# A change to a kernel

A Trainium2 kernel in raw Bass. Each change is traced through the code before it is run; then its result is given, and at the end why.

## The inputs

The reference program's inputs, by name, type and shape:

~~~text
x: float32 [1250, 768]
src: int32 [20000]
dst: int32 [20000]
L0_gnn_norm_g: float32 [768]
L0_gnn_norm_b: float32 [768]
L0_gnn_W1: float32 [768, 768]
L0_gnn_a_src1: float32 [4, 192]
L0_gnn_a_dst1: float32 [4, 192]
L0_gnn_b1: float32 [768]
L0_gnn_W2: float32 [768, 192]
L0_gnn_a_src2: float32 [2, 96]
L0_gnn_a_dst2: float32 [2, 96]
L0_gnn_b2: float32 [192]
L0_gnn_Wu: float32 [960, 768]
L0_gnn_bu: float32 [768]
L0_mix_w_qkv: float32 [768, 2304]
L0_mix_w_proj: float32 [768, 768]
L0_mix_b_proj: float32 [768]
L0_ffn_router_w: float32 [768, 8]
L0_ffn_w_gate: float32 [8, 768, 768]
L0_ffn_w_up: float32 [8, 768, 768]
L0_ffn_w_down: float32 [8, 768, 768]
L0_ffn_ws_gate: float32 [768, 384]
L0_ffn_ws_up: float32 [768, 384]
L0_ffn_ws_down: float32 [384, 768]
L0_ffn_sg_w: float32 [768, 1]
L0_ffn_sg_b: float32 [1]
~~~

## The kernel

This version passes the check below. Parts that the changes do not touch are left out, as marked.

~~~python
from contextlib import ExitStack
import concourse.bass as bass
from concourse import mybir
F32 = mybir.dt.float32
BF16 = mybir.dt.bfloat16
F16 = mybir.dt.float16
I32 = mybir.dt.int32
U32 = mybir.dt.uint32
U16 = mybir.dt.uint16
ALU = mybir.AluOpType
ACT = mybir.ActivationFunctionType
AX = mybir.AxisListType
# ... lines 13 to 16 left out
ARENA = 52900
SMALL = 3420
class Handoff:
    def __init__(self, ready, freed, slots, first=0):
        self.ready, self.freed, self.slots, self.first = ready, freed, slots, first
    def after(self, jobs):
        assert jobs % 2 == 0
        return Handoff(self.ready, self.freed, self.slots, self.first + jobs)
    def wait_free(self, pe, q):
        if q >= self.slots:
            p = self.first + q - self.slots
# ... lines 28 to 30 left out
    def wait_filled(self, eng, q):
        eng.wait_ge(self.ready, self.first + q + 1)
    def taken(self, ins, q):
        ins.then_inc(self.freed[q % 2], 1)
    def wait_all_taken(self, eng, n):
        eng.wait_ge(self.freed[0], (self.first + n) // 2)
        eng.wait_ge(self.freed[1], (self.first + n) // 2)
class Chain:
    def __init__(self, eng, sem):
        self.eng, self.sem, self.n = eng, sem, 0
# ... lines 41 to 44 left out
    def wait(self, but=0):
        if self.n > but:
# ... lines 47 to 53 stand in the diff
    T = N // NT
    E = src.shape[0]
    EC = E // T
    H1, C1 = a_src1.shape
    H2, C2 = a_src2.shape
    NH = 12
    DG = 3
    G = -(-N // DG)
    NBK = NT * DG
# ... lines 63 to 68 stand in the diff
    NTM = (2 * N + NE * (P - 1)) // P
    assert T * NT == N and T * EC == E and T <= P and G <= 512 and NTM % 2 == 1
    NG = [(i * G, min(G, N - i * G)) for i in range(DG)]
    with ExitStack() as ctx:
        def sem(name):
            return ctx.enter_context(nc.semaphore(name))
        arena = ctx.enter_context(nc.sbuf_tensor("arena", [P, ARENA], F32))
        ps = [ctx.enter_context(nc.psum_tensor(f"bank{i}", [P, 512], F32)) for i in range(8)]
        def words(off, n, dt=F32):
            v = arena[:, off:off + n]
            return v if dt == F32 else v.bitcast(dt)
        small_at = [0]
        def small(n, dt=F32):
# ... lines 82 to 84 left out
            assert small_at[0] <= SMALL, small_at
# ... lines 86 to 95 left out
        later = small(EC, BF16)
# ... lines 97 to 107 left out
        s1 = small(NT * 8).rearrange("p (t h s a) -> p t h s a", t=NT, h=2, s=2)
# ... lines 109 to 114 left out
        s02 = small(2 * NT).rearrange("p (b t) -> p b t", b=2)
        rec = small(NT)
        slot_i = small(EC, I32)
        edge_v = small(EC, I32)
        bucket_row = small(NCH)
        offs_i = small(NCH, I32)
# ... lines 121 to 125 left out
        D0 = C0 + KD * N
        E0 = D0 + KD * N
        G0 = E0 + 776 * KD
# ... lines 129 to 134 stand in the diff
        mixed_dram = scratch("mixed_rows", [N, D], F32)
        xg_dram = scratch("expert_in", [NTM * P, D], F32)
        yg_dram = scratch("expert_out", [NTM * P, D], F32)
# ... lines 138 to 158 left out
        s_slot = sem("slots_ready")
        s_inval = sem("table_invalid")
        s_invmem = sem("invalid_words")
        s_scat = sem("edges_scattered")
        s_tabin = sem("table_in")
        s_wa = sem("wa_ready")
        s_h1ones = sem("h1_ones")
# ... lines 166 to 171 stand in the diff
        XT = Handoff(sem("banks_filled"), [sem("banks_taken_act"), sem("banks_taken_dve")], 4)
        HH = XT.after(4 * NT)
        xs = words(A0, NT * D).rearrange("p (t d) -> p t d", t=NT)
        rescale = words(B0, N).rearrange("p (t m) -> p t m", t=NT)
        var2 = words(B0 + N, NT)
        std2 = words(B0 + N + NT, NT)
        rstd2 = words(B0 + N + 2 * NT, NT)
        avec = words(F0 + 4 * C1, 2 * D)
        xnT = words(C0, KD * N).rearrange("p (k n) -> p k n", k=KD)
        xmT = words(D0, KD * N).rearrange("p (k n) -> p k n", k=KD)
        w1x = words(E0, 776 * KD).rearrange("p (k h n) -> p k h n", k=KD, h=2)
        h1 = words(F0, 772 * NT).rearrange("p (t h c) -> p t h c", t=NT, h=H1)
        ttr_junk = words(F0, 4 * C1).rearrange("p (b c) -> p b c", b=4)
        g = G0
        onehot = words(g, EC * NBK // 2, BF16).rearrange("p (c b) -> p c b", c=EC)
        g += EC * NBK // 2
        base0 = words(g, EC * NBK // 2, BF16).rearrange("p (c b) -> p c b", c=EC)
        g += EC * NBK // 2
        EC1 = EC - P
        base1 = words(g, EC1 * NBK // 2, BF16).rearrange("p (c b) -> p c b", c=EC1)
        g += EC1 * NBK // 2
        ef = words(g, 6 * EC).rearrange("p (i c) -> p i c", i=6)
        src_i, dst_i, src_f, dst_f, st_f, dg_f = [ef[:, i, :] for i in range(6)]
        g += 6 * EC
# ... lines 196 to 203 left out
        cmpb = words(g, NCH // 2, BF16)
        g += NCH // 2
# ... lines 206 to 236 left out
        counts = counts_flat.rearrange("p (t n) -> p t n", t=NT)
# ... lines 238 to 281 left out
        s_mixout = [sem(f"mix_out{i}") for i in range(2)]
        m = A0 + CW16
        out1_at = m
        out1 = [words(m + h * NT * C1, NT * C1).rearrange("p (t c) -> p t c", t=NT) for h in range(H1)]
        m += H1 * NT * C1
        assert m <= F0
        m = C0
        mask = words(m, NT * N // 2, BF16).rearrange("p (t n) -> p t n", t=NT)
        m += NT * N // 2
        NPT = 3
        lat0 = m
        ptile = words(m, NPT * N).rearrange("p (b n) -> p b n", b=NPT)
        m += NPT * N
        ubuf = words(m, 2 * N).rearrange("p (b n) -> p b n", b=2)
        res0 = m
        m += 2 * N
        tbuf = words(m, 2 * N).rearrange("p (b n) -> p b n", b=2)
        m += 2 * N
        rowbuf = words(m, 3 * N).rearrange("p (b n) -> p b n", b=3)
# ... lines 301 to 313 stand in the diff
        m = F0 + NT * H2 * (C2 + 1)
        out2 = words(m, NT * H2 * C2).rearrange("p (t h c) -> p t h c", t=NT, h=H2)
        m += NT * H2 * C2
        out2T = words(m, H2 * N).rearrange("p (h n) -> p h n", h=H2)
        m += H2 * N
        assert m <= C0
        x2 = words(A0, NT * D).rearrange("p (t d) -> p t d", t=NT)
# ... lines 321 to 336 left out
        s_u = sem("head_u")
        s_t = sem("head_t")
# ... lines 339 to 342 left out
        s_hout = sem("head_out")
        s_h2ones = sem("h2_ones")
        OT = HH.after(2 * NT)
# ... lines 346 to 350 left out
        for first, H in ((0, H1), (H1, H2)):
# ... lines 352 to 354 left out
        def row_no(kind, n):
            return row_order.index((kind, n))
# ... lines 357 to 400 left out
        def route(n, dt=F32):
# ... lines 402 to 404 left out
            assert route_at[0] <= route1, (route_at, route1)
# ... lines 406 to 429 left out
        eend = route(1)
        ecmp = route(NTM, BF16)
# ... lines 432 to 443 stand in the diff
        s_lg = sem("logits_psum")
        s_lgsb = sem("logits_sb")
# ... lines 446 to 497 left out
        def ffn_sync(sp):
            sp.wait_ge(s_hout, NT * (H1 + H2))
# ... lines 500 to 505 left out
            sp.wait_ge(s_zero, 16 * NTM)
# ... lines 507 to 510 left out
            sp.wait_ge(s_fin_taken, 2 * NT)
# ... lines 512 to 524 left out
        def ffn_pool(pool):
# ... lines 526 to 532 left out
            pool.wait_ge(s_zero, 16 * NTM)
# ... lines 534 to 540 left out
            pool.wait_ge(s_yout[0], 16 * (NTM // 2 + 1))
            pool.wait_ge(s_yout[1], 16 * (NTM // 2))
# ... lines 543 to 548 left out
        def ffn_pe(pe):
            pe.wait_ge(s_fin_taken, 2 * NT)
# ... lines 551 to 614 left out
            tp.matmul(ps[7][0:1, 0:NTM], ones_b[0:NE, 0:1], ecmp[0:NE, 0:NTM], start=True, stop=True).then_inc(s_bk, 1)
# ... lines 616 to 678 left out
        def ffn_act(act):
            act.wait_ge(s_stats, 3)
            sc.activation(std[0:T], mv[0:T, :, 1], ACT.Sqrt, bias=epst[0:T]).then_inc(s_std, 1)
# ... lines 682 to 688 left out
            sc.activation(ex2[0:T], ex2[0:T], ACT.Exp).then_inc(s_exout, 1)
            act.wait_ge(s_sgb, 16)
            sc.activation(alpha[0:T], lg[0:T, :, NE], ACT.Sigmoid, bias=sgb[0:T]).then_inc(s_exout, 1)
            def shared_silu(t):
# ... lines 693 to 695 left out
                sc.activation(sg_s[0:T, t % 2], ps[2 * (t % 2)][0:T, 0:HS], ACT.Silu).then_inc(s_ssil, 1)
            def shared_hT(t):
# ... lines 698 to 700 left out
                sc.activation(sg_hT[:, t % 2].rearrange("p k n -> p (k n)"), ps[4 + t % 2][:, 0:KS * T], ACT.Copy).then_inc(s_shTs, 1)
# ... lines 702 to 715 left out
            def tile(j, b):
# ... lines 717 to 719 left out
                for i in range(2):
                    act.wait_ge(s_g, 2 * j + 1 + i)
                    sc.activation(gs[:, b, i * 384:(i + 1) * 384], ps[i][:, 0:384], ACT.Silu).then_inc(s_silu, 1)
# ... lines 723 to 727 left out
                sc.activation(yb[:, b, 0:384], ps[4][:, 0:384], ACT.Copy).then_inc(s_ya, 1)
# ... lines 729 to 736 left out
        def ffn_dve(dve, step, norm_stats):
            stt = dv.scalar_tensor_tensor
            dve.wait_ge(s_fin_taken, 2 * NT)
            norm_stats(x2).then_inc(s_stats, 1)
# ... lines 741 to 752 left out
            dve.wait_ge(s_zero, 16 * NTM)
# ... lines 754 to 781 left out
            dv.tensor_scalar(ecmp[0:NE, 0:NTM], iota[0:NE, 0:NTM], eend[0:NE], None, ALU.is_ge).then_inc(s_cmp, 1)
# ... lines 783 to 793 left out
            dv.tensor_scalar(etile_i[0:1], ps[7][0:1, 0:NTM], float(NE - 1), None, ALU.min).then_inc(s_et, 1)
# ... lines 795 to 815 left out
            def shared_out(t):
                for hf in range(2):
                    dve.wait_ge(s_sdn, 2 * t + hf + 1)
                    cols = x2[0:T, t, hf * 384:(hf + 1) * 384]
                    stt(out=cols, in0=ps[6 + hf][0:T, 0:384], scalar=alpha[0:T, t:t + 1], in1=cols,
# ... lines 821 to 844 left out
            for q in range(2 * NT):
                t, k = q // 2, q % 2
                dve.wait_ge(s_gath[q % NGB], 16 * (q // NGB + 1))
                if k:
# ... lines 849 to 854 stand in the diff
            sp.dma_start(dst_i.bitcast(I32)[0:T], dst.rearrange("(p c) -> p c", p=T)).then_inc(s_edges, 16)
            for g in range(5):
                rows_dma(sp, xs[0:T, 2 * g:2 * g + 2], x_rows[:, 2 * g:2 * g + 2], s_x[g])
            sp.dma_start(avec[:, 0:D], a_src1.rearrange("h c -> (h c)").partition_broadcast(P)).then_inc(s_avec, 16)
# ... lines 859 to 864 stand in the diff
            sp.dma_start(wq[:, :, :], w_qkv[:, 0:D].rearrange("(k p) n -> p k n", p=P)).then_inc(s_wq, 16)
            sp.wait_ge(s_slot, 1)
# ... lines 867 to 869 left out
            sp.wait_ge(s_scat, 16 * EC)
# ... lines 871 to 879 left out
            sp.wait_ge(s_den, KD * DG)
            load_wout(1)
            sp.wait_ge(s_mixT, KD * DG)
            sp.dma_start(w2x[:, :, 0:192], W2.rearrange("(k p) n -> p k n", p=P)).then_inc(s_w2, 16)
            sp.dma_start(avec2[:, 0:192], a_src2.rearrange("h c -> (h c)").partition_broadcast(P)).then_inc(s_w2, 16)
            sp.dma_start(avec2[:, 192:384], a_dst2.rearrange("h c -> (h c)").partition_broadcast(P)).then_inc(s_w2, 16)
            for q in range(2 * NT):
                hf, t = q // NT, q % NT
# ... lines 888 to 893 stand in the diff
                sp.wait_ge(s_mixout[i], 32 * NT)
            sp.wait_ge(s_ptused, NT * (H1 + H2))
            sp.wait_ge(s_t, NT * (H1 + H2))
            sp.wait_ge(s_e, NT * (H1 + H2))
            for t in range(NT):
                if t >= 2:
# ... lines 900 to 905 stand in the diff
            step = Chain(pool, s_pool)
# ... lines 907 to 922 left out
            pl.affine_select(out=later, in_=later, compare_op=ALU.is_ge, fill=0.0, base=-1,
                             pattern=[[1, EC]], channel_multiplier=-1).then_inc(s_const, 1)
# ... lines 925 to 930 left out
            pool.wait_ge(s_slot, 1)
# ... lines 932 to 937 stand in the diff
            def transposes(which):
# ... lines 939 to 971 left out
            def chunk_buckets():
                pe.wait_ge(s_cmp, 1)
                tp.matmul(ps[4][0:1, 64:64 + NCH], ones_b[0:NBK, 0:1], cmpb[0:NBK, 0:NCH], start=True, stop=True).then_inc(s_bk, 1)
# ... lines 975 to 980 left out
            for b in range(NBK):
                ins = tp.matmul(ps[5][0:EC1, b:b + 1], onehot[0:T, P:EC, b], ones_b[0:T, 0:1], start=True, stop=True)
# ... lines 983 to 986 left out
            for t in range(NT):
                for hf in range(2):
                    q = 2 * t + hf
                    HH.wait_free(pe, q)
# ... lines 991 to 993 left out
                    HH.filled(ins)
                if t == 0:
                    edge_counts()
                elif t == 1:
                    edge_starts()
                elif 2 * t - 3 <= RJ:
                    edge_rank(2 * t - 4)
# ... lines 1001 to 1006 stand in the diff
                pe.wait_ge(s_kfeat, 2 * t + 2)
# ... lines 1008 to 1014 left out
            for t in range(NT):
                for hf in range(2):
                    if t >= 1:
                        pe.wait_ge(s_kexp, 2 * (t - 1) + hf + 1)
                    for k in range(KD):
                        ins = tp.matmul(ps[hf][0:T, 0:384], xnT[:, k, t * T:(t + 1) * T],
                                        wkv[:, k, hf * 384:(hf + 1) * 384], start=(k == 0), stop=(k == KD - 1))
                    ins.then_inc(s_kready, 1)
                for hf in range(2):
                    if t >= 1:
                        pe.wait_ge(s_vsb, 2 * (t - 1) + hf + 1)
                    for k in range(KD):
                        ins = tp.matmul(ps[2 + hf][0:T, 0:384], xnT[:, k, t * T:(t + 1) * T],
# ... lines 1028 to 1033 left out
            steps = [(mb, i) for mb in range(KD) for i in range(DG)]
            def attend(s):
                mb, i = steps[s]
                n0, n = NG[i]
# ... lines 1038 to 1042 left out
            def chunk_products(i):
                for j in range(2 * i, min(2 * i + 2, NCH)):
                    pe.wait_ge(s_ohb, j + 1)
                    if j >= 2:
                        pe.wait_ge(s_acc, j - 1)
                    tp.matmul(ps[4 + j % 2][0:T, 0:G], ohs[:, j % 4, 0:T], ohd[:, j % 4, 0:G],
                              start=True, stop=True).then_inc(s_cps, 1)
            pe.wait_ge(s_kexp, 2 * NT)
            pe.wait_ge(s_vsb, 2 * NT)
            pair = 0
            for s, (mb, i) in enumerate(steps):
                n0, n = NG[i]
                if s >= 2:
                    pe.wait_ge(s_qexp, s - 1)
                for k in range(KD):
                    ins = tp.matmul(ps[s % 2][:, 0:n], wq[:, k, mb * P:(mb + 1) * P], xnT[:, k, n0:n0 + n],
                                    start=(k == 0), stop=(k == KD - 1))
# ... lines 1060 to 1074 stand in the diff
                if t == 0:
                    pe.wait_ge(s_wout[hf], 32)
                if q >= 2:
                    pe.wait_ge(s_mixrow, q - 1)
                for k in range(2 * KD):
                    lhs = (xnT if k < KD else mixT)[:, k % KD, t * T:(t + 1) * T]
# ... lines 1081 to 1090 stand in the diff
                pe.wait_ge(s_cf, st + 1)
                if st >= 2:
                    pe.wait_ge(s_mask, 3 * (st - 1))
                for dt in range(NT):
                    bank = ps[(st % 2) * 4 + dt // 4]
                    ins = tp.transpose(bank[0:T, (dt % 4) * T:(dt % 4 + 1) * T],
                                       tbuf[0:T, st % 2, dt * T:(dt + 1) * T], ident[0:T, 0:T])
                ins.then_inc(s_mskT, 1)
            pe.wait_ge(s_mask, 3 * NT)
            def row_to_banks(r):
                pe.wait_ge(s_diag, r + 1)
                for i in range(DG):
                    if r:
                        pe.wait_ge(s_row, 3 * (r - 1) + i + 1)
# ... lines 1105 to 1121 stand in the diff
                                            start=(st == 0 and dt % 2 == 0), stop=(st == NT - 1 and dt % 2 == 1),
# ... lines 1123 to 1128 stand in the diff
                    q = 2 * t + hf
                    OT.wait_free(pe, q)
                    c0 = hf * 384
                    for i in range(3):
                        c = c0 + i * P
                        if c // C1 == (c + P - 1) // C1:
                            ins = tp.transpose(ps[q % 4][:, i * T:(i + 1) * T],
                                               out1[c // C1][0:T, t, c % C1:c % C1 + P], ident[0:T, 0:T])
                        else:
                            a, n = c // C1, C1 - c % C1
                            tp.matmul(ps[q % 4][0:n, i * T:(i + 1) * T], out1[a][0:T, t, c % C1:C1], ident[0:T, 0:T],
                                      start=True, stop=True)
                            ins = tp.matmul(ps[q % 4][n:P, i * T:(i + 1) * T], out1[a + 1][0:T, t, 0:P - n],
# ... lines 1142 to 1145 left out
            for t in range(NT):
                H2H.wait_free(pe, t)
                for k in range(KD):
                    ins = tp.matmul(ps[t % 4][0:T, 0:196], out1T[:, k, t * T:(t + 1) * T], w2x[:, k, :],
                                    start=(k == 0), stop=(k == KD - 1))
                H2H.filled(ins)
# ... lines 1152 to 1157 stand in the diff
                for h in range(H2):
                    ins = tp.transpose(ps[t % 4][0:C2, h * T:(h + 1) * T], out2[0:T, t, h, :], ident[0:T, 0:T])
# ... lines 1160 to 1162 left out
            for t in range(NT):
                for hf in range(2):
                    q = 2 * t + hf
                    if q >= 2:
                        pe.wait_ge(s_fin_taken, q - 1)
                    for h in range(H2):
# ... lines 1169 to 1174 stand in the diff
            step = Chain(act, s_act)
            def take_xT(which):
                for t in range(NT):
                    q = (which * NT + t) * 2
                    XT.wait_filled(act, q)
                    if which == 0:
                        XT.taken(sc.activation(xnT[:, 0:3, t * T:(t + 1) * T],
                                               ps[q % 4][:, 0:3 * T].rearrange("p (k n) -> p k n", k=3), ACT.Copy), q)
                    else:
                        for i in range(3):
                            ins = sc.activation(xmT[:, i, t * T:(t + 1) * T], ps[q % 4][:, i * T:(i + 1) * T],
                                                ACT.Identity, scale=gcol[:, i:i + 1], bias=bcol[:, i:i + 1])
# ... lines 1187 to 1190 left out
            act.dma_start(b2col[0:C2], b2.rearrange("(h p) -> p h", p=C2), allow_slow_non_contiguous=True).then_inc(s_b2, 16)
            act.wait_ge(s_const, 10)
            for j in range(NTM):
                act.dma_start(xg_dram[j * P:(j + 1) * P], zeros).then_inc(s_zero, 16)
            act.wait_ge(s_stats, 1)
            sc.activation(std[0:T], mv[0:T, :, 1], ACT.Sqrt, bias=epst[0:T]).then_inc(s_std, 1)
            act.wait_ge(s_stats, 2)
            sc.activation(std2[0:T], var2[0:T], ACT.Sqrt, bias=epst[0:T]).then_inc(s_std, 1)
# ... lines 1199 to 1201 left out
            def take_h1(q):
                t = q // 2
                HH.wait_filled(act, q)
                sc.activation(h1[0:T, t, 0:2, 0:C1], ps[q % 4][0:T, 0:384].rearrange("p (h c) -> p h c", h=2), ACT.Copy)
                HH.taken(sc.activation(s1[0:T, t, 0].rearrange("p s a -> p (s a)"), ps[q % 4][0:T, 384:388], ACT.Copy), q)
# ... lines 1207 to 1212 stand in the diff
                    if 2 * t + hf >= 2:
                        act.wait_ge(s_kfeat, 2 * t + hf - 1)
                    sc.activation(ebuf[0:T, hf, 0:384], ps[hf][0:T, 0:384], ACT.Exp)
                    sc.activation(rbuf[0:T, hf, 0:384], ps[hf][0:T, 0:384], ACT.Relu).then_inc(s_kexp, 1)
            for s in range(KD * DG):
                n = NG[s % DG][1]
                act.wait_ge(s_qpsum, s + 1)
                act.wait_ge(s_kfeat, 2 * NT)
                if s >= 2:
# ... lines 1222 to 1227 stand in the diff
                elif st == 0:
                    act.wait_ge(s_mixrow, 2 * NT)
                    act.wait_ge(s_acc, NCH)
                sc.activation(tbuf[0:T, st % 2], counts[0:T, st, 0:N], ACT.Copy).then_inc(s_cf, 1)
            def copy_row(kind, n):
# ... lines 1233 to 1263 stand in the diff
                for i in range(3):
                    ins = sc.activation(out1T[:, i, t * T:(t + 1) * T], ps[q % 4][:, i * T:(i + 1) * T],
                                        ACT.Identity, bias=b1col[:, i:i + 1])
                OT.taken(ins, q)
            for t in range(0, NT, 2):
                H2H.wait_filled(act, t)
# ... lines 1270 to 1275 stand in the diff
                for h in range(H2):
# ... lines 1277 to 1282 stand in the diff
            step = Chain(dve, s_dve)
            stt = dv.scalar_tensor_tensor
# ... lines 1285 to 1291 left out
            for k in range(2, NT):
                step.wait()
                step(stt(out=st_f[0:T], in0=src_f[0:T], scalar=float(k * T), in1=st_f[0:T], op0=ALU.is_ge, op1=ALU.add))
            for k in range(2, DG):
                step.wait()
                step(stt(out=dg_f[0:T], in0=dst_f[0:T], scalar=float(k * G), in1=dg_f[0:T], op0=ALU.is_ge, op1=ALU.add))
            step.wait()
            step(stt(out=src_f[0:T], in0=st_f[0:T], scalar=-float(T), in1=src_f[0:T], op0=ALU.mult, op1=ALU.add))
            step(stt(out=dst_f[0:T], in0=dg_f[0:T], scalar=-float(G), in1=dst_f[0:T], op0=ALU.mult, op1=ALU.add))
            step(stt(out=st_f[0:T], in0=st_f[0:T], scalar=float(DG), in1=dg_f[0:T], op0=ALU.mult, op1=ALU.add))
            step.wait()
            step(stt(out=src_f[0:T], in0=src_f[0:T], scalar=float(SRS), in1=dst_f[0:T], op0=ALU.mult, op1=ALU.add))
            step.wait()
            dv.tensor_copy(edge_v[0:T], src_f[0:T])
            dv.tensor_tensor(onehot[0:T], iota[0:T, 0:NBK].unsqueeze(1).to_broadcast([T, EC, NBK]),
                             st_f[0:T].unsqueeze(2).to_broadcast([T, EC, NBK]), ALU.is_equal).then_inc(s_oh, 1)
# ... lines 1308 to 1348 left out
            for k in range(KD):
                for h in range(H1):
                    for s in range(2):
                        step.wait(but=3)
# ... lines 1353 to 1375 left out
            def bucket_starts():
# ... lines 1377 to 1380 left out
                dv.tensor_scalar(cmpb[0:NBK, 0:NCH], iota[0:NBK, 0:NCH], junk8[0:NBK, 0:1], None, ALU.is_ge).then_inc(s_cmp, 1)
            def edge_rank(j):
                dve.wait_ge(s_rank, j + 1)
                cs = slice(RC * j, RC * j + RC)
                step.wait(but=1)
# ... lines 1386 to 1390 left out
            def edge_slots():
# ... lines 1392 to 1397 left out
                stt(out=slot_i[0:T], in0=src_i.bitcast(I32)[0:T], scalar=float(NCH), in1=dst_i.bitcast(I32)[0:T],
                    op0=ALU.mult, op1=ALU.add).then_inc(s_slot, 1)
                dve.wait_ge(s_bk, 1)
                dv.tensor_scalar(offs_i[0:1], ps[4][0:1, 64:64 + NCH], float(NBK - 1), float(G), ALU.min, ALU.mult).then_inc(s_offs, 1)
            dve.wait_ge(s_wa, 1)
            dve.wait_ge(s_inval, 16)
            dv.memset(h1[0:T, :, :, C1:C1 + 1], 1.0).then_inc(s_h1ones, 1)
            def take_h1(t):
                q = 2 * t + 1
                HH.wait_filled(dve, q)
                dv.tensor_copy(h1[0:T, t, 2:4, 0:C1], ps[q % 4][0:T, 0:384].rearrange("p (h c) -> p h c", h=2))
                HH.taken(dv.tensor_copy(s1[0:T, t, 1].rearrange("p s a -> p (s a)"), ps[q % 4][0:T, 384:388]), q)
            edge_totals()
            for t in range(NT):
# ... lines 1412 to 1414 left out
                elif t == 1:
                    bucket_starts()
                elif 2 * t - 3 <= RJ:
                    edge_rank(2 * t - 4)
# ... lines 1419 to 1424 stand in the diff
            for t in range(NT):
                for hf in range(2):
# ... lines 1427 to 1429 left out
                    stt(out=kbuf[0:T, t % 2, hf * 384:(hf + 1) * 384], in0=ebuf[0:T, hf, 0:384], scalar=1.0,
# ... lines 1431 to 1450 left out
            def mix_out(s):
                mb, i = s // DG, s % DG
                n0, n = NG[i]
# ... lines 1454 to 1468 left out
            for t in range(NT):
                step(dv.tensor_copy(counts[0:T, t, t * T:(t + 1) * T], ident[0:T, 0:T]))
            step.wait()
            def onehots(j):
                if j >= NCH:
# ... lines 1474 to 1479 left out
            def count_pair(i):
                for j in range(2 * i, min(2 * i + 2, NCH)):
                    off = dve.value_load(offs_i[0:1, j:j + 1], min_val=0, max_val=(NBK - 1) * G)
                    o = counts_flat[0:T, bass.ds(off, G)]
                    dve.wait_ge(s_cps, j + 1)
                    if j:
                        dve.wait_ge(s_acc, j)
                    dv.tensor_tensor(o, o, ps[4 + j % 2][0:T, 0:G], ALU.add).then_inc(s_acc, 1)
                    onehots(j + 2)
            dve.wait_ge(s_offs, 1)
            onehots(0)
            onehots(1)
            pair = 0
            for s in range(KD * DG):
                n = NG[s % DG][1]
                dve.wait_ge(s_qexp, s + 1)
                if s >= 2:
# ... lines 1497 to 1514 stand in the diff
                if q >= 2:
                    dve.wait_ge(s_mixout[q % 2], 32 * (q // 2))
                dv.tensor_tensor(mrow[0:T, q % 2], ps[q % 2][0:T, 0:384],
# ... lines 1518 to 1523 stand in the diff
                for i, (a, n) in enumerate([(0, 4), (4, 4), (8, 2)]):
                    dv.tensor_scalar(mask[0:T, a:a + n, st * T:(st + 1) * T],
                                     ps[(st % 2) * 4 + i][0:T, 0:n * T].rearrange("p (d m) -> p d m", d=n), 0.0, MASKED,
                                     ALU.is_equal, ALU.mult).then_inc(s_mask, 1)
            dve.wait_ge(s_mask, 3 * NT)
            dve.wait_ge(s_w2, 48)
            for k in range(KD):
# ... lines 1531 to 1537 stand in the diff
            step.wait()
            dv.memset(junk8[:, 3:4], 0.0).then_inc(s_wa2, 1)
            dve.wait_ge(s_wa2, 1)
            def heads(H, C, first, score, dest):
                def diag(kind, n, col):
                    r = row_no(kind, n)
                    if r >= 2:
                        dve.wait_ge(s_rowps, 3 * (r - 1))
                    dv.tensor_tensor(diags[0:T, r % 2].rearrange("p (t m) -> p t m", t=NT),
                                     ident[0:T, 0:T].unsqueeze(1).to_broadcast([T, NT, T]),
                                     col.unsqueeze(2).to_broadcast([T, NT, T]), ALU.mult).then_inc(s_diag, 1)
# ... lines 1549 to 1556 stand in the diff
                    step.wait()
                    step(dv.tensor_tensor(zt[0:T], smax[0:T], sdst, ALU.add))
                    step(dv.tensor_scalar(s02[0:T, n % 2], ssrc, SLOPE, None, ALU.mult))
                    step.wait()
                    step(stt(out=mt[0:T], in0=zt[0:T], scalar=SLOPE, in1=zt[0:T], op0=ALU.mult, op1=ALU.max))
                    step.wait()
                    dve.wait_ge(s_diag, row_no("a", n))
                    step(dv.tensor_tensor(arow[0:T], sdst, mt[0:T], ALU.subtract))
                    step(stt(out=brow[0:T], in0=sdst, scalar=SLOPE, in1=mt[0:T], op0=ALU.mult, op1=ALU.subtract))
                    step.wait()
                    diag("a", n, arow[0:T])
                    diag("b", n, brow[0:T])
                def rows_out(n):
                    dve.wait_ge(s_ptused, NT * (n + 1))
                    if n == 0:
                        for i in range(2):
                            dve.wait_ge(s_mixout[i], 32 * NT)
                    else:
                        dve.wait_ge(s_hout, NT * n)
                    for b in range(NT // 2):
                        step(dv.reciprocal(rec[0:T, 2 * b:2 * b + 2],
                                           ps[3 + b][0:T, 0:2 * (C + 1)].rearrange("p (d c) -> p d c", d=2)[:, :, C]))
                    step.wait()
                    for dt in range(NT):
                        dv.tensor_scalar(dest(n - first, dt), ps[3 + dt // 2][0:T, (dt % 2) * (C + 1):(dt % 2) * (C + 1) + C],
                                         rec[0:T, dt:dt + 1], None, ALU.mult).then_inc(s_hout, 1)
                def weigh(n, st):
                    j = n * NT + st
# ... lines 1585 to 1587 left out
                    stt(out=ptile[0:T, j % NPT], in0=tbuf[0:T, j % 2], scalar=1.0, in1=counts[0:T, st, 0:N],
                        op0=ALU.min, op1=ALU.mult).then_inc(s_pt, 1)
# ... lines 1590 to 1602 stand in the diff
                        dve.wait_ge(s_u, j + 1)
                        if st == 0:
# ... lines 1605 to 1620 stand in the diff
                for i in range(3):
                    ins = dv.tensor_scalar(out1T[:, 3 + i, t * T:(t + 1) * T], ps[q % 4][:, i * T:(i + 1) * T],
                                           b1col[:, 3 + i:4 + i], None, ALU.add)
                OT.taken(ins, q)
            dv.memset(h2[0:T, :, :, C2:C2 + 1], 1.0).then_inc(s_h2ones, 1)
            for t in range(1, NT, 2):
                H2H.wait_filled(dve, t)
                dv.tensor_copy(h2[0:T, t, :, 0:C2], ps[t % 4][0:T, 0:192].rearrange("p (h c) -> p h c", h=2))
# ... lines 1629 to 1634 stand in the diff
                for h in range(H2):
                    ins = dv.tensor_scalar(out2T[0:C2, h, t * T:(t + 1) * T], ps[t % 4][0:C2, h * T:(h + 1) * T],
                                           b2col[0:C2, h:h + 1], None, ALU.add)
                O2.taken(ins, t)
            for t in range(NT):
# ... lines 1640 to 1642 left out
                for hf in range(2):
                    q = 2 * t + hf
                    dve.wait_ge(s_fin, q + 1)
                    ins = dv.tensor_tensor(x2[0:T, t, hf * 384:(hf + 1) * 384], ps[q % 2][0:T, 0:384],
                                           mixin[0:T, t % 2, hf * 384:(hf + 1) * 384], ALU.add)
                    ins.then_inc(s_fin_taken, 1)
# ... lines 1649 to 1654 stand in the diff
        'L0_mix_w_proj', 'L0_mix_b_proj', 'L0_ffn_router_w', 'L0_ffn_w_gate', 'L0_ffn_w_up', 'L0_ffn_w_down',
        'L0_ffn_ws_gate', 'L0_ffn_ws_up', 'L0_ffn_ws_down', 'L0_ffn_sg_w', 'L0_ffn_sg_b']
_OUTS = [((1250, 768), 'float32')]
def kernel(**inputs):
# ... lines 1659 to 1664 left out
    for name in _INS:
        a = _np.ascontiguousarray(inputs[name])
        arrays[f"in_{name}_dram"] = a
        args.append(nc.dram_tensor(f"in_{name}_dram", a.shape, _mybir.dt.from_np(a.dtype), kind="ExternalInput").ap())
    for i, (shape, dtype) in enumerate(_OUTS):
        dt = _mybir.dt.from_np(_np.dtype(dtype))
        args.append(nc.dram_tensor(f"out_{i}_dram", shape, dt, kind="ExternalOutput").ap())
# ... lines 1672 to 1675 left out
~~~

## The check

Each version is built for the chip and then run in the instruction-level simulator with its race detector on. The run must end, and the outputs must be finite and agree with the reference within bounds. A version can fail by a data race, a semaphore race, a deadlock, NaN or inf, wrong values, a read of memory that it has not written, or a refusal by the build. The simulator fills memory that was never written with NaN and refuses most reads of bytes that still belong to an earlier tile.

## Change 1, to the kernel above

~~~diff
--- before.py
+++ after.py
@@ -47,7 +47,7 @@
             self.eng.wait_ge(self.sem, self.n - but)
 def gps_layer(nc, x, src, dst, norm_g, norm_b, W1, a_src1, a_dst1, b1, W2, a_src2, a_dst2, b2, Wu, bu,
               w_qkv, w_proj, b_proj, router_w, w_gate, w_up, w_down, ws_gate, ws_up, ws_down, sg_w, sg_b,
-              out):
+              out, upto=99, dbg=None):
     N, D = x.shape
     KD = D // P
     NT = 10
@@ -63,6 +63,7 @@
     CW = DG * G
     NCH = (E + NBK * (P - 1)) // P
     NCH += NCH % 2
+    NPQ = max(0, NCH // 2 - 4 * 2 * NT)
     SRS = 512
     NE = router_w.shape[1]
     HS = ws_gate.shape[1]
@@ -129,6 +130,7 @@
         assert G0 + 6700 <= ARENA
         x_rows = x.rearrange("(t p) d -> p t d", p=T)
         out_rows = out.rearrange("(t p) d -> p t d", p=T)
+        dram = {}
         def scratch(name, shape, dt):
             return nc.dram_tensor(name, shape, dt, kind="Internal").ap()
         edge_table = scratch("edge_table", [P * NCH, 1], I32)
@@ -166,6 +168,7 @@
         s_dve = sem("dve_step")
         s_act = sem("act_step")
         s_pool = sem("pool_step")
+        s_dbg = sem("dbg")
         s_offs = sem("chunk_offsets")
         s_fin_taken = sem("gnn_taken")
         s_zero = sem("slots_zeroed")
@@ -301,13 +304,19 @@
         m += 3 * N
         diags = words(m, 2 * N).rearrange("p (b n) -> p b n", b=2)
         m += 2 * N
-        junk = words(m, N, BF16).rearrange("p (b n) -> p b n", b=2)
-        m += N
+        junk = words(m, N // 2, BF16)
+        m += N // 2
         w2x = words(m, KD * 196).rearrange("p (k n) -> p k n", k=KD)
         m += KD * 196
         avec2 = words(m, 2 * H2 * C2)
         m += 2 * H2 * C2
-        assert m <= ARENA - D, m
+        rowbuf2 = words(m, 2 * N).rearrange("p (b n) -> p b n", b=2)
+        m += 2 * N
+        assert m <= ARENA, m
+        def row_at(kind, n):
+            if kind == "s":
+                return rowbuf[:, 0]
+            return rowbuf2[:, "ab".index(kind)] if n % 2 else rowbuf[:, 1 + "ab".index(kind)]
         out1T = words(lat0, KD * N).rearrange("p (k n) -> p k n", k=KD)
         assert KD * N <= 9 * N
         h2 = words(F0, NT * H2 * (C2 + 1)).rearrange("p (t h c) -> p t h c", t=NT, h=H2)
@@ -432,12 +441,27 @@
         etile = route(NTM)
         etile_i = route(NTM, I32)
         eused_i = route(NE, I32)
+        s_dummy = None
         block = ctx.enter_context(nc.Block())
         tp, dv, sc, pl = nc.tensor, nc.vector, nc.scalar, nc.gpsimd
         rowsplit = [(0, T // 5 * 5 - 5), (T - 5, 5)]
         def rows_dma(q, to, frm, s):
             for a, n in rowsplit:
                 q.dma_start(to[a:a + n], frm[a:a + n]).then_inc(s, 16)
+        dbg_waits, dbg_outs = [], []
+        if upto == 1:
+            HH.wait_all_taken(type("L", (), {"wait_ge": lambda self, s, v: dbg_waits.append((s, v))})(), 2 * NT)
+            dbg_waits += [(s_slot, 1), (s_scat, 16 * EC), (s_offs, 1), (s_zero, 16 * NTM)]
+            dbg_outs += [("d_h1", h1[0:T]), ("d_s1", s1[0:T]), ("d_v", edge_v[0:T]), ("d_offs", offs_i[0:1]), ("d_xnT", xnT)]
+        if upto == 2:
+            dbg_waits += [(s_mixout[0], 320), (s_mixout[1], 320), (s_scat, 16 * EC), (s_zero, 16 * NTM)]
+            dbg_outs += [("d_mix", mixed_dram)]
+        if upto == 3:
+            dbg_waits += [(s_hout, NT * H1), (s_zero, 16 * NTM)]
+            dbg_outs += [("d_cnt", counts[0:T]), ("d_o1", out1[0][0:T]), ("d_o1b", out1[3][0:T])]
+        if upto == 5:
+            dbg_waits += [(s_fin_taken, 2 * NT), (s_zero, 16 * NTM)]
+            dbg_outs += [("d_x2", x2[0:T]), ("d_h2", h2[0:T])]
         s_ws = sem("shared_weights_in")
         s_sgb = sem("sg_bias_in")
         s_xf = sem("xf_ready")
@@ -849,6 +873,14 @@
                     dve.wait_ge(s_comb, q)
                 stt(out=x2[0:T, t], in0=gath[0:T, q % NGB], scalar=gate[0:T, t, k:k + 1], in1=x2[0:T, t],
                     op0=ALU.mult, op1=ALU.add).then_inc(s_comb, 1)
+        def finish_sync(sp):
+            n = 0
+            for s, v in dbg_waits:
+                sp.wait_ge(s, v)
+            for name, ap in dbg_outs:
+                sp.dma_start(dbg[name], ap).then_inc(s_dbg, 16)
+                n += 16
+            sp.wait_ge(s_dbg, n)
         @block.sync
         def _(sp):
             sp.dma_start(src_i.bitcast(I32)[0:T], src.rearrange("(p c) -> p c", p=T)).then_inc(s_edges, 16)
@@ -859,6 +891,9 @@
             sp.dma_start(avec[:, D:2 * D], a_dst1.rearrange("h c -> (h c)").partition_broadcast(P)).then_inc(s_avec, 16)
             for hf in range(2):
                 sp.dma_start(w1x[:, :, hf, 0:384], W1[:, hf * 384:(hf + 1) * 384].rearrange("(k p) n -> p k n", p=P)).then_inc(s_w1, 16)
+            if upto < 2:
+                finish_sync(sp)
+                return
             XT.wait_all_taken(sp, 4 * NT)
             sp.dma_start(wkv[:, :, :], w_qkv[:, D:3 * D].rearrange("(k p) n -> p k n", p=P)).then_inc(s_wkv, 16)
             HH.wait_all_taken(sp, 2 * NT)
@@ -888,6 +923,12 @@
                 sp.wait_ge(s_mixrow, q + 1)
                 rows_dma(sp, mixed_dram.rearrange("(t p) d -> p t d", p=T)[:, t, hf * 384:(hf + 1) * 384],
                          mrow[0:T, q % 2], s_mixout[q % 2])
+            if upto < 3:
+                finish_sync(sp)
+                return
+            if upto < 5:
+                finish_sync(sp)
+                return
             OT.wait_all_taken(sp, 2 * NT)
             sp.dma_start(wub[0:C2], Wu[D:D + H2 * C2].rearrange("(h p) n -> p h n", p=C2)).then_inc(s_wub, 16)
             for i in range(2):
@@ -900,6 +941,9 @@
                     sp.wait_ge(s_resfree, t - 1)
                 rows_dma(sp, mixin[0:T, t % 2], mixed_dram.rearrange("(t p) d -> p t d", p=T)[:, t], s_res[t % 2])
                 rows_dma(sp, xin[0:T, t % 2], x_rows[:, t], s_res[t % 2])
+            if upto < 6:
+                finish_sync(sp)
+                return
             ffn_sync(sp)
         @block.gpsimd
         def _(pool):
@@ -932,6 +976,8 @@
             for c in range(EC):
                 pl.indirect_dma_start(edge_table[:, :], bass.IndirectOffsetOnAxis(ap=slot_i[0:T, c:c + 1], axis=0),
                                       edge_v[0:T, c:c + 1], None).then_inc(s_scat, 16)
+            if upto < 6:
+                return
             ffn_pool(pool)
         @block.tensor
         def _(pe):
@@ -1001,6 +1047,8 @@
                     edge_rank(2 * t - 3)
                 if 2 * t - 2 == RJ:
                     chunk_buckets()
+            if upto < 2:
+                return
             HH.wait_all_taken(pe, 2 * NT)
             pe.wait_ge(s_wkv, 16)
             def kv_accumulate(t):
@@ -1060,15 +1108,12 @@
                 ins.then_inc(s_qpsum, 1)
                 if s == 0:
                     pe.wait_ge(s_kvblk, 1)
-                chunk_products(pair)
-                pair += 1
+                if s >= len(steps) - NPQ:
+                    chunk_products(pair)
+                    pair += 1
                 if s >= 1:
                     attend(s - 1)
-                    chunk_products(pair)
-                    pair += 1
             attend(len(steps) - 1)
-            chunk_products(pair)
-            pair += 1
             pe.wait_ge(s_mixT, len(steps))
             for q in range(2 * NT):
                 hf, t = q // NT, q % NT
@@ -1081,10 +1126,12 @@
                     ins = tp.matmul(ps[q % 2][0:T, 0:384], lhs, wout[hf][:, k, :], start=(k == 0), stop=(k == 2 * KD - 1))
                     if k == 2 * KD - 1:
                         ins.then_inc(s_mixps, 1)
-                    if k % 4 == 3:
+                    if k % 3 == 2:
                         chunk_products(pair)
                         pair += 1
             assert 2 * pair >= NCH
+            if upto < 3:
+                return
             pe.wait_ge(s_mixrow, 2 * NT)
             pe.wait_ge(s_acc, NCH)
             for st in range(NT):
@@ -1105,17 +1152,21 @@
                     tp.matmul(ps[i][:, 0:NG[i][1]], ones[0:T, :], diags[0:T, r % 2, NG[i][0]:NG[i][0] + NG[i][1]],
                               start=True, stop=True).then_inc(s_rowps, 1)
             def heads(layer, H, C, hsrc, first):
-                row_to_banks(row_no("s", first))
-                for n in range(first, first + H):
+                def rows_for(n):
                     row_to_banks(row_no("a", n))
                     row_to_banks(row_no("b", n))
                     if n + 1 < first + H:
                         row_to_banks(row_no("s", n + 1))
-                    if n:
-                        pe.wait_ge(s_hout, NT * n)
+                row_to_banks(row_no("s", first))
+                rows_for(first)
+                for n in range(first, first + H):
                     for st in range(NT):
                         j = n * NT + st
+                        if st == NT - 1 and n + 1 < first + H:
+                            rows_for(n + 1)
                         pe.wait_ge(s_pt, j + 1)
+                        if st == 0 and n:
+                            pe.wait_ge(s_hout, NT * n)
                         for dt in range(NT):
                             o = ps[3 + dt // 2][0:T, (dt % 2) * (C + 1):(dt % 2 + 1) * (C + 1)]
                             ins = tp.matmul(o, ptile[0:T, j % NPT, dt * T:(dt + 1) * T], hsrc[0:T, st, n - first, :],
@@ -1123,6 +1174,8 @@
                                             skip_group_check=True)
                         ins.then_inc(s_ptused, 1)
             heads(1, H1, C1, h1, 0)
+            if upto < 4:
+                return
             pe.wait_ge(s_hout, NT * H1)
             for t in range(NT):
                 for hf in range(2):
@@ -1152,6 +1205,8 @@
             H2H.wait_all_taken(pe, NT)
             pe.wait_ge(s_h2ones, 1)
             heads(2, H2, C2, h2, H1)
+            if upto < 5:
+                return
             pe.wait_ge(s_hout, NT * (H1 + H2))
             for t in range(NT):
                 O2.wait_free(pe, t)
@@ -1169,6 +1224,8 @@
                         ins = tp.matmul(ps[q % 2][0:T, 0:384], out2T[0:C2, h, t * T:(t + 1) * T],
                                         wub[0:C2, h, hf * 384:(hf + 1) * 384], start=(h == 0), stop=(h == H2 - 1))
                     ins.then_inc(s_fin, 1)
+            if upto < 6:
+                return
             ffn_pe(pe)
         @block.scalar
         def _(act):
@@ -1207,6 +1264,8 @@
             act.wait_ge(s_inval, 16)
             for t in range(NT):
                 take_h1(2 * t)
+            if upto < 2:
+                return
             for t in range(NT):
                 for hf in range(2):
                     act.wait_ge(s_kready, 2 * t + hf + 1)
@@ -1222,6 +1281,10 @@
                     act.wait_ge(s_qfeat, s - 1)
                 sc.activation(ebuf[:, s % 2, 0:n], ps[s % 2][:, 0:n], ACT.Exp)
                 sc.activation(rbuf[:, s % 2, 0:n], ps[s % 2][:, 0:n], ACT.Relu).then_inc(s_qexp, 1)
+            if upto < 4:
+                pass
+            if upto < 3:
+                return
             for st in range(NT):
                 if st >= 2:
                     act.wait_ge(s_mskT, st - 1)
@@ -1233,31 +1296,36 @@
                 r = row_no(kind, n)
                 for i in range(DG):
                     act.wait_ge(s_rowps, 3 * r + i + 1)
-                    sc.activation(rowbuf[:, "sab".index(kind), NG[i][0]:NG[i][0] + NG[i][1]], ps[i][:, 0:NG[i][1]],
+                    sc.activation(row_at(kind, n)[:, NG[i][0]:NG[i][0] + NG[i][1]], ps[i][:, 0:NG[i][1]],
                                   ACT.Copy).then_inc(s_row, 1)
             def heads(H, first):
-                copy_row("s", first)
-                for n in range(first, first + H):
-                    if n:
-                        act.wait_ge(s_t, NT * n)
+                def lower(n, st):
+                    j = n * NT + st
+                    if j >= 2:
+                        act.wait_ge(s_t, j - 1)
+                    sc.activation(ubuf[0:T, j % 2], row_at("b", n)[0:T], ACT.Identity, bias=s02[0:T, n % 2, st:st + 1])\
+                        .then_inc(s_u, 1)
+                def rows_for(n):
                     copy_row("a", n)
                     copy_row("b", n)
                     act.wait_ge(s_row, 3 * row_no("b", n) + 3)
-                    def lower(st):
-                        j = n * NT + st
-                        if j >= 2:
-                            act.wait_ge(s_t, j - 1)
-                        sc.activation(ubuf[0:T, j % 2], rowbuf[0:T, 2], ACT.Identity, bias=s02[0:T, n % 2, st:st + 1]).then_inc(s_u, 1)
-                    lower(0)
+                    lower(n, 0)
                     if n + 1 < first + H:
                         copy_row("s", n + 1)
+                copy_row("s", first)
+                rows_for(first)
+                for n in range(first, first + H):
                     for st in range(NT):
                         j = n * NT + st
                         if st + 1 < NT:
-                            lower(st + 1)
+                            lower(n, st + 1)
                         act.wait_ge(s_t, j + 1)
                         sc.activation(tbuf[0:T, j % 2], tbuf[0:T, j % 2], ACT.Exp).then_inc(s_e, 1)
+                    if n + 1 < first + H:
+                        rows_for(n + 1)
             heads(H1, 0)
+            if upto < 4:
+                return
             for t in range(NT):
                 q = 2 * t
                 OT.wait_filled(act, q)
@@ -1270,6 +1338,8 @@
                 sc.activation(h2[0:T, t, :, 0:C2], ps[t % 4][0:T, 0:192].rearrange("p (h c) -> p h c", h=2), ACT.Copy)
                 H2H.taken(sc.activation(s2[0:T, t].rearrange("p s a -> p (s a)"), ps[t % 4][0:T, 192:196], ACT.Copy), t)
             heads(H2, H1)
+            if upto < 5:
+                return
             for t in range(0, NT, 2):
                 O2.wait_filled(act, t)
                 act.wait_ge(s_b2, 16)
@@ -1277,6 +1347,8 @@
                     ins = sc.activation(out2T[0:C2, h, t * T:(t + 1) * T], ps[t % 4][0:C2, h * T:(h + 1) * T],
                                         ACT.Identity, bias=b2col[0:C2, h:h + 1])
                 O2.taken(ins, t)
+            if upto < 6:
+                return
             ffn_act(act)
         @block.vector
         def _(dve):
@@ -1419,6 +1491,8 @@
                     edge_rank(2 * t - 3)
                 if 2 * t - 2 == RJ:
                     edge_slots()
+            if upto < 2:
+                return
             HH.wait_all_taken(dve, 2 * NT)
             step(dv.memset(vbuf[0:T, :, :, P:P + 1], 1.0))
             step.wait()
@@ -1497,18 +1571,15 @@
                     dve.wait_ge(s_den, s - 1)
                 stt(out=qbuf[:, s % 2, 0:n], in0=ebuf[:, s % 2, 0:n], scalar=1.0, in1=rbuf[:, s % 2, 0:n],
                     op0=ALU.min, op1=ALU.add).then_inc(s_qfeat, 1)
-                count_pair(pair)
-                pair += 1
+                if s >= KD * DG - NPQ:
+                    count_pair(pair)
+                    pair += 1
                 if s >= 1:
                     mix_out(s - 1)
-                    count_pair(pair)
-                    pair += 1
             mix_out(KD * DG - 1)
-            count_pair(pair)
-            pair += 1
             for q in range(2 * NT):
                 hf = q // NT
-                for i in range(2):
+                for i in range(3):
                     count_pair(pair)
                     pair += 1
                 dve.wait_ge(s_mixps, q + 1)
@@ -1518,6 +1589,8 @@
                                  biasb[0:T, hf * 384:(hf + 1) * 384], ALU.add).then_inc(s_mixrow, 1)
                 count_pair(pair)
                 pair += 1
+            if upto < 3:
+                return
             dve.wait_ge(s_acc, NCH)
             for st in range(NT):
                 dve.wait_ge(s_mskT, st + 1)
@@ -1531,7 +1604,7 @@
                 for h in range(H2):
                     for s in range(2):
                         step.wait(but=3)
-                        ins = dv.tensor_tensor_reduce(junk[:, s, h * C2:(h + 1) * C2], w2x[:, k, h * C2:(h + 1) * C2],
+                        ins = dv.tensor_tensor_reduce(junk[:, (2 * h + s) * C2:(2 * h + s + 1) * C2], w2x[:, k, h * C2:(h + 1) * C2],
                                                       avec2[:, s * 192 + h * C2:s * 192 + (h + 1) * C2], 1.0, 0.0,
                                                       ALU.mult, ALU.add, w2x[:, k, 192 + 2 * s + h:193 + 2 * s + h])
                         step(ins)
@@ -1549,8 +1622,8 @@
                 def largest(n, dt):
                     if dt == 0:
                         dve.wait_ge(s_row, 3 * row_no("s", n) + 3)
-                    step.wait(but=1)
-                    step(dv.tensor_tensor_reduce(junk[0:T, dt % 2], mask[0:T, dt], rowbuf[0:T, 0], 1.0, -3.0e38,
+                    step.wait()
+                    step(dv.tensor_tensor_reduce(junk[0:T], mask[0:T, dt], rowbuf[0:T, 0], 1.0, -3.0e38,
                                                  ALU.add, ALU.max, smax[0:T, dt:dt + 1]))
                 def dst_rows(n):
                     ssrc, sdst = score(n - first)
@@ -1590,13 +1663,13 @@
                 diag("s", first, score(0)[0])
                 for dt in range(NT):
                     largest(first, dt)
+                def rows_for(n):
+                    dst_rows(n)
+                    if n + 1 < first + H:
+                        diag("s", n + 1, score(n + 1 - first)[0])
+                rows_for(first)
                 for n in range(first, first + H):
                     more = n + 1 < first + H
-                    dst_rows(n)
-                    if more:
-                        diag("s", n + 1, score(n + 1 - first)[0])
-                    if n > first:
-                        rows_out(n - 1)
                     ssrc = score(n - first)[0]
                     for st in range(NT):
                         j = n * NT + st
@@ -1605,16 +1678,23 @@
                             dve.wait_ge(s_row, 3 * row_no("b", n) + 3)
                         if j >= 2:
                             dve.wait_ge(s_pt, j - 1)
-                        stt(out=tbuf[0:T, j % 2], in0=rowbuf[0:T, 1], scalar=ssrc[:, st:st + 1], in1=ubuf[0:T, j % 2],
+                        stt(out=tbuf[0:T, j % 2], in0=row_at("a", n)[0:T], scalar=ssrc[:, st:st + 1], in1=ubuf[0:T, j % 2],
                             op0=ALU.add, op1=ALU.max).then_inc(s_t, 1)
+                        if st == 0 and n > first:
+                            rows_out(n - 1)
                         if st >= 1:
                             weigh(n, st - 1)
-                        if more:
-                            largest(n + 1, st)
+                        if more and st < NT - 2:
+                            for dt in range(NT * st // (NT - 2), NT * (st + 1) // (NT - 2)):
+                                largest(n + 1, dt)
+                        elif more and st == NT - 2:
+                            rows_for(n + 1)
                     weigh(n, NT - 1)
                 rows_out(first + H - 1)
             heads(H1, C1, 0, lambda h: (s1[0:T, :, h // 2, 0, h % 2], s1[0:T, :, h // 2, 1, h % 2]),
                   lambda h, dt: out1[h][0:T, dt])
+            if upto < 4:
+                return
             for t in range(NT):
                 q = 2 * t + 1
                 OT.wait_filled(dve, q)
@@ -1629,6 +1709,8 @@
                 H2H.taken(dv.tensor_copy(s2[0:T, t].rearrange("p s a -> p (s a)"), ps[t % 4][0:T, 192:196]), t)
             H2H.wait_all_taken(dve, NT)
             heads(H2, C2, H1, lambda h: (s2[0:T, :, 0, h], s2[0:T, :, 1, h]), lambda h, dt: out2[0:T, dt, h])
+            if upto < 5:
+                return
             dve.wait_ge(s_b2, 16)
             for t in range(1, NT, 2):
                 O2.wait_filled(dve, t)
@@ -1649,6 +1731,8 @@
                     if hf:
                         dve.wait_ge(s_fin_taken, q + 1)
                 dv.memset(junk8[:, 2:3], 0.0).then_inc(s_resfree, 1)
+            if upto < 6:
+                return
             ffn_dve(dve, step, norm_stats)
 _INS = ['x', 'src', 'dst', 'L0_gnn_norm_g', 'L0_gnn_norm_b', 'L0_gnn_W1', 'L0_gnn_a_src1', 'L0_gnn_a_dst1', 'L0_gnn_b1',
         'L0_gnn_W2', 'L0_gnn_a_src2', 'L0_gnn_a_dst2', 'L0_gnn_b2', 'L0_gnn_Wu', 'L0_gnn_bu', 'L0_mix_w_qkv',
~~~

### Trace

1. Hunks in order.
   - Signature: `upto=99, dbg=None`.
   - New scalar `NPQ`; new names `dram`, `s_dbg` and `s_dummy`.
   - `junk` halves to `N // 2` words. `w2x` and `avec2` move down by 625 words. New `rowbuf2` and `row_at`. The bound becomes ARENA.
   - Debug lists, `finish_sync`, and early returns on every engine.
   - PE: chunk pairs move from the attention steps to the projection (`k % 3 == 2`). `heads` issues the next head's rows at `st == NT - 1`, and the `s_hout` wait moves behind the `s_pt` wait.
   - ACT: rows go to `row_at`, and `rows_for(n + 1)` follows the head's loop.
   - DVE: `count_pair` is rescheduled. `junk` is indexed flat. `largest` runs unevenly. `rows_for(n + 1)` comes at `st == NT - 2`, and `rows_out(n - 1)` comes after the first `s_t` of head n.

2. Debug paths. With `upto=99` every `if upto < k` is false, both lists stay empty and `finish_sync` is never called. `s_dbg` is allocated but neither waited on nor incremented. The visible call path supplies no other value. Nothing changes at run time.

3. Do the chunk pairs still add up? The projection has 20 values of q. For k in 0..11, `k % 3 == 2` hits 2, 5, 8 and 11, so 80 pairs. `NPQ = max(0, NCH//2 - 80)` supplies the rest in the last NPQ of 18 steps. The old schedule held 36 + 60 = 96 pairs, so the passing shape has NCH//2 <= 96 and NPQ <= 16. DVE has NPQ plus 20 × (3 + 1), the same total. `assert 2 * pair >= NCH` closes the count.

4. Can that schedule block? For one q, PE issues three pairs, then the k = 11 matmul that raises `s_mixps`, then the fourth pair. DVE counts three pairs, waits `s_mixps >= q + 1`, writes `mrow` and counts the fourth. Products for pair i need `s_acc` only through pair i-1, and the onehots come from `onehots(j + 2)` in that same pair. In the last NPQ attention steps both engines do that step's pair before `attend(s - 1)` / `mix_out(s - 1)`. The order matches. The wait inside `onehots` is left out. Banks 4 and 5 and the `s_acc` waits are unchanged.

5. Space. From C0: mask 6250, ptile 3750, ubuf 2500, tbuf 2500, rowbuf 3750, diags 2500, junk 625, w2x 1176, avec2 384, rowbuf2 2500, in all 25935 words. The passing `G0 + 6700 <= ARENA` with G0 = C0 + 19656 gives C0 <= 26544, so m <= 52479 words = 209916 bytes, against 211600. The new assert holds. The old bound reserved the last D words, and part of what occupies them is in left-out lines. C0 itself is not printed either.

6. Does the shifted `w2x` hit something live? SP loads it after `s_mixT`, while the projection and the counts still run. Its range is now G0+2219 to G0+3395. The middle-phase buffers of lines 238 to 281 are left out, so this stays a possible race that the printed lines neither prove nor exclude.

7. `junk`. The flat slots `(2h + s) * 96` end at 384 of 1250 elements. They are four separate slots, and `step.wait(but=3)` frees the one from four steps back. `largest` now uses one buffer and takes a full `step.wait()` each time. Its ranges for st 0..7 are 10·st//8 to 10·(st+1)//8: 0-1, 1-2, 2-3, 3-5, 5-6, 6-7, 7-8, 8-10. All ten are covered.

8. Row buffers. Even n uses rowbuf[1] and [2]; odd n uses rowbuf2[0] and [1]. Head 1's copies go to rowbuf2 while DVE may still read head 0's a row, so they do not collide. Head 2's copies into rowbuf[1] follow ACT's waits `s_t >= j + 1` through the end of head 1, hence after every read of head 0. `s02[n % 2]` is double as before.

9. Now the head schedule, starting with row numbers. PE issues s0, then a0, b0, s1, then a1, b1, s2. So s0=0, a0=1, b0=2, s1=3, a1=4, b1=5, s2=6. Lines 352 to 354 build `row_order` and are left out, but ACT, PE and DVE all issue rows in this order. `row_to_banks(r)` waits `s_diag >= r + 1` and raises `s_rowps` three times.

10. First trips, head 0. DVE runs `diag("s", 0)` and the `largest` calls, then `rows_for(0)`: diags a0, b0, s1. For s1, r = 3 and the wait is `s_rowps >= 6`, rows 0 and 1. PE is in `rows_for(first)` by then and supplies a0 once ACT has copied s0. This start closes. At st=0 DVE issues t(0), at st=1 t(1) and `weigh(0, 0)`, so `s_pt` = 1. PE at st=0 waits `s_pt >= 1` and proceeds.

11. Middle, st=8 on DVE, j=8. It issues t(8), then `weigh(0, 7)`, whose increment brings `s_pt` to 8. Then `elif more and st == NT - 2: rows_for(n + 1)` calls `rows_for(1)` before `weigh(0, 8)`, which belongs to iteration st=9.
   - `dst_rows(1)` → `diag("a", 1)`: r=4, waits `s_rowps >= 9`, rows 0 to 2. Met by PE's first `rows_for`.
   - `diag("b", 1)`: r=5, waits `s_rowps >= 12`, rows 0 to 3. s1 is in PE's first `rows_for` too, so this is met.
   - `if n + 1 < first + H` is 2 < 4, so `diag("s", 2)`: r=6, `dve.wait_ge(s_rowps, 3 * (r - 1))` = 15, rows 0 to 4. Row 4 is a1.

12. When does PE issue a1? Only in `if st == NT - 1 and n + 1 < first + H: rows_for(n + 1)`, at st=9. Before that, PE's st=8 trip has j=8 and executes `pe.wait_ge(s_pt, j + 1)` = 9. The ninth `s_pt` increment is `weigh(0, 8)`, which DVE issues only after leaving `rows_for(1)`. PE holds at `s_pt` 8 < 9 with `s_rowps` at 12, and DVE holds at `s_rowps` 12 < 15.

13. Can another engine or a pending item break it? The only `s_pt` increment shown is in `weigh`, and the only `s_rowps` increments are in `row_to_banks`. Neither stream can pass its own wait, because each engine runs its program in order. ACT has done the Exp of st=8 and then waits for `s_t >= 10`, t(9), which DVE has not issued. SP waits on `s_ptused` and `s_t` totals. Nothing supplies the missing counts. Timing has no part in it; the cycle follows from program order. The old code had no such cycle: DVE did `weigh(n, NT - 1)` before the next head's `dst_rows`, and PE finished all ten trips before the next rows.

14. Remaining places. The `s_hout` wait now follows `s_pt` for st=0. DVE's `rows_out(n - 1)` at st=0 precedes `weigh(n, 0)`, so that order is consistent. In layer 2, H2=2 gives no third s row, so `rows_for` there has no such wait. The run never reaches it.

15. Weighing. The moved `w2x` and the reserved tail words are possible races on unseen layout. The cycle in head 0 is certain on every schedule: DVE waits for row a1 from PE, and PE waits for `weigh(0, 8)` from DVE. The forecast is a deadlock in the first layer's heads. The rest is a real schedule with inert debug exits, not a stub.

Verdict before the run: it deadlocks (chance of passing: 4 in 100).

### Result

The version deadlocked.

~~~text
DeadlockException: Deadlock detected!
simulate(): machine quiescent with 48 timeline(s) still parked — deadlock:
  core 0 I-12442: parked on SemWait { wait: SyncWait { sync_type: semaphore, id: 176, ant_name: Some("row_psum"), wait_mode: sem_ge_imm, wait_value: Some(15), wait_reg: None }, receive_overhead_ns: 7 }
  core 0 I-153: parked on SemWait { wait: SyncWait { sync_type: semaphore, id: 140, ant_name: Some("banks_taken_act"), wait_mode: sem_ge_imm, wait_value: Some(40), wait_reg: None }, receive_overhead_ns: 0 }
  core 0 I-3086: parked on SemWait { wait: SyncWait { sync_type: semaphore, id: 182, ant_name: Some("head_p"), wait_mode: sem_ge_imm, wait_value: Some(9), wait_reg: None }, receive_overhead_ns: 29 }
[cut]
~~~

## Trying a fix

Steps 11 and 12 found this cycle: "row_psum" 15 is the Vector engine's wait in `diag("s", 2)`, "head_p" 9 the Tensor engine's at st=8. The rows must precede that wait; moving their trip to `NT - 2` keeps the early rows on both engines.

~~~diff
--- before.py
+++ after.py
@@ -1163,5 +1163,5 @@
                     for st in range(NT):
                         j = n * NT + st
-                        if st == NT - 1 and n + 1 < first + H:
+                        if st == NT - 2 and n + 1 < first + H:
                             rows_for(n + 1)
                         pe.wait_ge(s_pt, j + 1)
~~~

After `weigh(0, 7)` the Tensor engine issues row a1, which lifts `s_rowps` to 15 and frees `diag("s", 2)`. It may then hold at row b1 until the Scalar engine copies a1, but that needs only t(9), which waits for `s_pt >= 8`. `weigh` for st=8 and st=9 likely needs only the retired `ptile` slots. Later heads repeat the order. The moved `w2x` and the reserved tail words remain the main risk, since their neighbours are left out. Chance of passing: 77 in 100.

The patched version passed the check.

The run confirms that the cycle is gone, and the patch cures it (not run on a chip). "The rows must precede that wait" is too wide: only a1 raises `s_rowps` to 15. With b1 and s2 also ahead, the products of st = 8 now follow ACT's copies of a1 and b1, which the cure does not need. What the try says of the `weigh` slots rests on lines 1585 to 1587, which are left out. No hunk was tested alone.

## Why change 1 failed

The rule comes from the code: each engine issues in program order, so no wait may need a count that another engine raises only after a wait for work that stands behind the first wait. Before the change, DVE ran `weigh(n, NT - 1)` before the next head's `dst_rows`, and PE ended its st loop before the next head's rows. A chip would be expected to hang too, since the Trainium skill's page on debugging hangs names unsatisfiable semaphore waits as a cause (not run).

The trace in hindsight. The trace's forecast of a deadlock was right. Steps 11 and 12 decided it. Step 13 is false where it says "SP waits on `s_ptused` and `s_t` totals". SP stands earlier, at `OT.wait_all_taken(sp, 2 * NT)`: `banks_taken_act` at 40 is (60 + 20) // 2. That wait is a consequence, and the cycle is untouched by it. Step 8 is false where it says that DVE may still read head 0's a row during head 1's copies: ACT makes them only after `s_t >= 10`, which follows the last of those reads. That they do not collide holds.

Step 9 relied on the unprinted `row_order`, and the 15 in the message bears it out. Steps 5 and 6 left the reserved tail words and the shifted `w2x` open on left-out lines. The deadlock does not settle them. The patched version keeps that layout, and the race detector did not object there.

To carry over. When work for the next iteration is pulled into the current loop on several engines, compare the highest count that each moved wait needs with what the other engines can issue without the work that stands behind that wait. Do this for every item moved: here the diags for a1 and b1 could be issued at DVE's new place as the change stood, but the one for s2, the row after b1, could not, because it needed a1, which PE issued only behind its wait for `weigh(0, 8)`.
